# A change to a kernel

A Trainium2 kernel in raw Bass. Each change is traced through the code before it is run; then its result is given, and at the end why.

## The inputs

The reference program's inputs, by name, type and shape:

~~~text
L0_attn_T: float32 [1, 4096, 256]
L0_attn_norm_scale: float32 [256]
L0_attn_in_w: float32 [512, 256]
L0_attn_in_b: float32 [512]
L0_attn_dw_w: float32 [256, 1, 3]
L0_attn_dw_b: float32 [256]
L0_attn_pw_w: float32 [256, 256]
L0_attn_pw_b: float32 [256]
L0_attn_f_win: float32 [64, 256]
L0_attn_f_wout: float32 [256, 64]
L0_attn_f_logA: float32 [64]
L0_attn_f_B: float32 [64]
L0_attn_f_C: float32 [64]
L0_attn_f_logdt: float32 []
L0_attn_b_win: float32 [64, 256]
L0_attn_b_wout: float32 [256, 64]
L0_attn_b_logA: float32 [64]
L0_attn_b_B: float32 [64]
L0_attn_b_C: float32 [64]
L0_attn_b_logdt: float32 []
L0_attn_out_w: float32 [256, 256]
L0_attn_out_b: float32 [256]
L0_ffn_Wg: float32 [256, 8]
L0_ffn_W11: float32 [8, 256, 512]
L0_ffn_W12: float32 [8, 256, 512]
L0_ffn_W2: float32 [8, 512, 256]
~~~

## The kernel

This version passes the check below. Parts that the changes do not touch are left out, as marked.

~~~python
from contextlib import ExitStack
import concourse.bass as bass
from concourse import mybir
F32 = mybir.dt.float32
F32R = mybir.dt.float32r
I32 = mybir.dt.int32
U32 = mybir.dt.uint32
BF16 = mybir.dt.bfloat16
ALU = mybir.AluOpType
ACT = mybir.ActivationFunctionType
AX = mybir.AxisListType
P = 128
L, D = 4096, 256
E, I, TOPK = 8, 512, 2
N = 64
DC, IC = D // P, I // P
NT = L // P
G = 4
CH = G * P
NCH = NT // G
ET = L * TOPK // P + E - 1
NQ = NT * TOPK
QB = 16
NQB = NQ // QB
ROWS = L + P
XG = 4
LN_EPS, RMS_EPS, SUM_EPS, A_EPS = 1e-5, 1e-6, 1e-8, 1e-6
C_NS, C_INB, C_DWW, C_DWB, C_PWB, C_LOGA, C_B, C_C, C_LOGDT = 0, 2, 6, 12, 14, 16, 17, 18, 19
NCOLS = 20
def build(nc, x, wg, w11, w12, w2, in_x, in_gate, pw, wint, woutt, out_wt, out_b, cols, out):
    ctx = ExitStack()
    with ctx:
        def sb(name, shape, dt=F32):
            return ctx.enter_context(nc.sbuf_tensor(name, shape, dt))
        def sem(name):
            return ctx.enter_context(nc.semaphore(name))
        xn_dram = nc.dram_tensor("xn_rows", [ROWS, D], F32, kind="Internal").ap()
        x1_dram = nc.dram_tensor("x1_rows", [ROWS, D], F32, kind="Internal").ap()
        gates_dram = nc.dram_tensor("gate_rows", [P * NT, E], F32, kind="Internal").ap()
        w11_lo_dram = nc.dram_tensor("w11_lo_rows", [P, E * DC * I], F32, kind="Internal").ap()
        w12_lo_dram = nc.dram_tensor("w12_lo_rows", [P, E * DC * I], F32, kind="Internal").ap()
        w2_lo_dram = nc.dram_tensor("w2_lo_rows", [P, E * IC * D], F32, kind="Internal").ap()
        w11_hi = sb("w11_hi", [P, E * DC, I], F32R)
        w12_hi = sb("w12_hi", [P, E * DC, I], F32R)
        with nc.sbuf_tensor("x_all", [P, NT, D], F32) as x_all:
            pass
        w2_raw = x_all[:]
        w2_hi = sb("w2_hi", [P, E * IC, D], F32R)
        wg_sb = sb("wg_sb", [P, DC, E])
        in_sb = sb("in_sb", [P, 2, DC * D])
# ... lines 51 to 60 left out
        before = sb("before", [P, P], BF16)[:]
# ... lines 62 to 70 left out
        ABAR, BBAR, UB, EXPA, DT, AA, ADT, DEN, RDEN, FRAC, ONE, UALL = range(12)
        with nc.sbuf_tensor("seq", [P, DC, L + 8], F32) as seq, nc.sbuf_tensor("gate", [P, DC, L], F32) as gate:
            pass
        lo_place = sb("w11_lo", [P, E * DC * I + DC * 8], F32R)
        w11_lo = lo_place[:, 0:E * DC * I].rearrange("p (k i) -> p k i", i=I)
        w12_lo = sb("w12_lo", [P, E * DC, I], F32R)[:]
        w11_raw = seq[:].rearrange("p h l -> p (h l)")[:, 0:E * DC * I].rearrange("p (k i) -> p k i", i=I)
        w12_raw = gate[:].rearrange("p h l -> p (h l)").rearrange("p (k i) -> p k i", i=I)
        with nc.sbuf_tensor("states", [P, 2, CH], F32) as states:
# ... lines 80 to 82 left out
        with nc.sbuf_tensor("work", [P, 7168], F32) as work:
# ... lines 84 to 90 left out
        lo2_place = sb("w2_lo", [P, 2 * IC * D + 8], F32R)
        w2_lo = lo2_place[:, 0:2 * IC * D].rearrange("p (c d) -> p c d", d=D)
# ... lines 93 to 97 left out
        tile_ends = sb("tile_ends", [P, E], I32)
# ... lines 99 to 123 left out
        W = CH + 2
# ... lines 125 to 144 left out
        def route_buffers(flat):
            tables = flat[:, 0:256].rearrange("p (t e) -> p t e", e=E), flat[:, 256:512].rearrange("p (t e) -> p t e", e=E).bitcast(U32)
            onehot = flat[:, 512:768].bitcast(BF16).rearrange("p (k t e) -> p k t e", k=TOPK, e=E)
            chosen = flat[:, 768:896].bitcast(BF16).rearrange("p (t e) -> p t e", e=E)
            return *tables, onehot, chosen, flat[:, 896:1024]
        route_mem = [route_buffers(a) for a in (work[:, 0:1024], in_sb[:].rearrange("p a n -> p (a n)"))]
        at_e = part(1024, NT, E)
        picked = part(1280, TOPK, NT, E)
# ... lines 153 to 162 left out
        zeros = states[:, 0, 0:D]
        w2_stage = [in_sb[:, h, :] for h in range(2)]
        bank = [ctx.enter_context(nc.psum_tensor(f"bank{k}", [P, 512], F32)) for k in range(8)]
        ps_t = bank[0:2]
        ps_p = bank[2:6]
        ps_l = bank[6]
        ps_u = bank[7]
        ps_x, ps_f = bank[0], bank[1]
        ps_t1, ps_u1 = [bank[0:2], [bank[3], bank[6]]], [bank[7], bank[2]]
        ps_g, ps_v = bank[2:4], bank[4:6]
        s_cols, s_setw, s_wg, s_attw = (sem(n) for n in ("s_cols", "s_setw", "s_wg", "s_attw"))
        s_w2 = [sem(f"s_w2_{b}") for b in range(2)]
        hi2_ready, lo2_ready, w2_lo_in = sem("hi2_ready"), sem("lo2_ready"), sem("w2_lo_in")
        w2_lo_out = [sem(f"w2_lo_out{b}") for b in range(2)]
        tap_ready, m_done, m_step, m_ready, lo_step, xlo_ready = (sem(n) for n in ("tap_ready", "m_done", "m_step", "m_ready", "lo_step", "xlo_ready"))
        pool_const, const_ready = sem("pool_const"), sem("const_ready")
        ssm_exp, ssm_step, wct_done, wct_ready = (sem(n) for n in ("ssm_exp", "ssm_step", "wct_done", "wct_ready"))
        pads_out = sem("pads_out")
        w11_in, w12_in = sem("w11_in"), sem("w12_in")
        x_all_in = [sem(f"x_all_in{k}") for k in range(NCH)]
        colsum_done, wg_ready = sem("colsum_done"), sem("wg_ready")
        hi11_ready, hi12_ready, lo11_ready, lo12_ready, lo_out, lo_in, xt_step = (sem(n) for n in ("hi11_ready", "hi12_ready", "lo11_ready", "lo12_ready", "lo_out", "lo_in", "xt_step"))
        x1_out = sem("x1_out")
        x_in = [sem(f"x_in{b}") for b in range(2)]
        x_out = [sem(f"x_out{b}") for b in range(2)]
        xn_out = [sem(f"xn_out{b}") for b in range(2)]
        ln_step, mv_ready, rstd_step, rstd_ready, norm_ready = (sem(n) for n in ("ln_step", "mv_ready", "rstd_step", "rstd_ready", "norm_ready"))
        tr_done, xnt_ready, logits_done, logits_copied = (sem(n) for n in ("tr_done", "xnt_ready", "logits_done", "logits_copied"))
        neg_mean, t_step = sem("neg_mean"), sem("t_step")
        kept, t_ready, res_step, res_ready = (sem(n) for n in ("kept", "t_ready", "res_step", "res_ready"))
        proj_done, xz_ready, states_in = sem("proj_done"), sem("xz_ready"), sem("states_in")
        u_done, u_ready, fwd_done = (sem(n) for n in ("u_done", "u_ready", "fwd_done"))
        bwd_done, y_done, yg_ready, o_done, x2_ready = (sem(n) for n in ("bwd_done", "y_done", "yg_ready", "o_done", "x2_ready"))
        route_step, route_exp, ranks_done, chosen_ready, order_ready, below_max, oh_ready, inv_used, inv_done, slots_ready, tiles_ready = (
            sem(n) for n in ("route_step", "route_exp", "ranks_done", "chosen_ready", "order_ready", "below_max", "oh_ready", "inv_used", "inv_done", "slots_ready", "tiles_ready"))
        gates_ready, gates_out, x_rstd = sem("gates_ready"), sem("gates_out"), sem("x_rstd")
        gates_here = [sem(f"gates_here{p}") for p in range(XG)]
        xg_in = [sem(f"xg_in{p}") for p in range(XG)]
        xg_tr, xt_ready, g_done, v_done, sg_ready, f_step, f_ready = (sem(n) for n in ("xg_tr", "xt_ready", "g_done", "v_done", "sg_ready", "f_step", "f_ready"))
        f_tr, ft_hi_ready, ft_ready, ye_done, ye_ready, added = (sem(n) for n in ("f_tr", "ft_hi_ready", "ft_ready", "ye_done", "ye_ready", "added"))
        block = ctx.enter_context(nc.Block())
        def rows(dram, c):
            return dram[bass.ds(c * CH, CH), :].rearrange("(j p) d -> p j d", p=P)
        GATHERS = [(ET - p + XG - 1) // XG for p in range(XG)]
        MIN_TILES = L * TOPK // P // E
        def load_up(q, j, e):
            k = slice(j * DC, (j + 1) * DC)
            q.dma_start(w11_raw[:, k, :], w11[bass.ds(e, 1)].rearrange("e (c p) i -> p (e c) i", p=P)).then_inc(w11_in, 16)
            q.dma_start(w12_raw[:, k, :], w12[bass.ds(e, 1)].rearrange("e (c p) i -> p (e c) i", p=P)).then_inc(w12_in, 16)
        def load_down(q, e):
            for h in range(2):
                q.dma_start(w2_stage[h].rearrange("p (c d) -> p c d", d=D),
                            w2[bass.ds(e, 1)].rearrange("e (c p) d -> p (e c) d", p=P)[:, 2 * h:2 * h + 2, :]).then_inc(s_w2[h], 16)
        def expert_of_slot(q, j):
            return q.value_load(order[0:1, j:j + 1].bitcast(I32), min_val=0, max_val=E - 1)
        @block.sync
        def _(sp):
            def load_x(k):
                sp.dma_start(x_all[:, k * G:(k + 1) * G, :], rows(x, k)).then_inc(x_all_in[k], 16)
            load_x(0)
            sp.dma_start(wg_sb[:], wg.rearrange("(c p) e -> p c e", p=P)).then_inc(s_wg, 16)
            for k in range(1, NCH):
# ... lines 225 to 227 left out
            sp.dma_start(woutt_sb, woutt).then_inc(s_setw, 16)
            sp.dma_start(x1_dram[0:L, :].rearrange("(p t) d -> p (t d)", p=P), x.rearrange("(p t) d -> p (t d)", p=P)).then_inc(x1_out, 16)
            sp.wait_ge(const_ready, 1)
            for dram in (xn_dram, x1_dram, out):
                sp.dma_start(dram[L:ROWS, :], zeros).then_inc(pads_out, 16)
            for k in range(NCH):
                sp.wait_ge(norm_ready, k + 1)
                sp.dma_start(rows(xn_dram, k), xn[k % 2]).then_inc(xn_out[k % 2], 16)
            sp.wait_ge(order_ready, 1)
            e = expert_of_slot(sp, 0)
            load_up(sp, 0, e)
            load_down(sp, e)
            def store_gates(r):
                sp.wait_ge(gates_ready, r + 1)
                sp.dma_start(gates_dram.rearrange("(p t) e -> p (t e)", p=P), logits[:].rearrange("p t e -> p (t e)")).then_inc(gates_out, 16)
            def load_w2_lo(r):
                for j in range(E):
                    b = j % 2
                    if j == 0:
                        sp.wait_ge(tiles_ready, r + 1)
                    if r == 0:
                        for h in range(2):
                            sp.wait_ge(w2_lo_out[h], 16 * (j + 1))
                    if j >= 2:
                        used = sp.value_load(tile_ends[0:1, j - 2:j - 1], min_val=0, max_val=ET) + (r * ET + 1)
                        sp.wait_ge(ye_done, used)
                    if 16 * j + E * 16 * r > 0:
                        sp.wait_ge(w2_lo_in, 16 * j + E * 16 * r)
                    sp.dma_start(w2_lo[:, b * IC:(b + 1) * IC, :].bitcast(F32).rearrange("p c d -> p (c d)"),
                                 w2_lo_dram[:, j * IC * D:(j + 1) * IC * D]).then_inc(w2_lo_in, 16)
                sp.wait_ge(w2_lo_in, E * 16 * (r + 1))
            store_gates(0)
            load_w2_lo(0)
            sp.dma_start(inx_sb, in_x.rearrange("(c p) n -> p c n", p=P)).then_inc(s_attw, 16)
            sp.dma_start(ing_sb, in_gate.rearrange("(c p) n -> p c n", p=P)).then_inc(s_attw, 16)
            sp.dma_start(outw_sb[:], out_wt.rearrange("(c p) n -> p c n", p=P)).then_inc(s_attw, 16)
            sp.dma_start(outb_sb[:], out_b.to_broadcast([P, D])).then_inc(s_attw, 16)
            sp.wait_ge(added, 16 * ET)
            for b in range(2):
                sp.dma_start(xin[b], rows(x1_dram, b)).then_inc(x_in[b], 16)
            with sp.Fori(0, NCH // 2 - 1) as j:
                for b in range(2):
# ... lines 270 to 289 left out
                store_x2(i, i % 2, NCH - 1 - i, None)
            for b in range(2):
                sp.wait_ge(xn_out[b], 16 * NCH)
                sp.wait_ge(x_out[b], 16 * (NCH // 2))
            sp.wait_ge(states_in, NCH)
            sp.dma_start(w11_lo.bitcast(F32).rearrange("p k i -> p (k i)"), w11_lo_dram).then_inc(lo_in, 16)
            sp.wait_ge(yg_ready, NCH)
            sp.dma_start(w12_lo.bitcast(F32).rearrange("p k i -> p (k i)"), w12_lo_dram).then_inc(lo_in, 16)
            store_gates(1)
            load_w2_lo(1)
            sp.wait_ge(pads_out, 48)
            for b in range(2):
                sp.wait_ge(x_out[b], 16 * (NCH // 2))
                sp.wait_ge(xn_out[b], 16 * NCH)
            sp.wait_ge(added, 2 * 16 * ET)
        @block.gpsimd
        def _(pool):
            step = 0
            def link(ins):
                nonlocal step
                step += 1
                ins.then_inc(pool_const, 1)
                pool.wait_ge(pool_const, step)
# ... lines 313 to 329 left out
            def rsqrt_x(k, b):
                pool.wait_ge(mv_ready, k + 1)
                here = slice(k * G, (k + 1) * G)
                nc.gpsimd.tensor_scalar(vars_[:, b, 1, :], mv[:, b, :, 0], -1.0, None, ALU.mult)
                nc.gpsimd.tensor_tensor(vars_[:, b, 0, :], mv[:, b, :, 1], ln_eps[:], ALU.add).then_inc(rstd_step, 1)
# ... lines 335 to 338 left out
            def rsqrt_ln(k, b):
                pool.wait_ge(mv_ready, k + 1)
                nc.gpsimd.tensor_tensor(vars_[:, b, 0, :], mv[:, b, :, 1], ln_eps[:], ALU.add).then_inc(rstd_step, 1)
                pool.wait_ge(rstd_step, k + 1)
                nc.gpsimd.tensor_tensor(rstd[:, b, 0, :], vars_[:, b, 0, :], neg_half[:], ALU.pow).then_inc(rstd_ready, 1)
            def rsqrt_rms(i, b):
# ... lines 345 to 351 left out
                pool.wait_ge(kept, i * 2 + 1)
                nc.gpsimd.tensor_tensor(x1_rstd[:, bass.ds(i * G, G)], vars_[:, b, 0, :], neg_half[:], ALU.pow).then_inc(kept, 1)
            def residual(i, m, b):
                pool.wait_ge(t_ready, i + 1)
# ... lines 356 to 361 left out
            def experts(r):
                base = r * ET
                def gather(t):
                    if t >= XG:
                        pool.wait_ge(xg_tr, t + (base + 1 - XG))
                    nc.gpsimd.indirect_dma_start(xg[t % XG], None, xn_dram,
                                                 bass.IndirectOffsetOnAxis(ap=idx_i[:, t:t + 1], axis=0)).then_inc(xg_in[t % XG], 16)
                def gather_gates(t):
                    nc.gpsimd.indirect_dma_start(gates_in[:, t % XG * E:(t % XG + 1) * E], None, gates_dram,
                                                 bass.IndirectOffsetOnAxis(ap=idx_g[:, t:t + 1], axis=0)).then_inc(gates_here[t % XG], 16)
                def scatter(t):
                    pool.wait_ge(ye_ready, t + (base + 1))
                    if t + base == 0:
                        pool.wait_ge(x1_out, 16)
                    if t + base > 0:
                        pool.wait_ge(added, 16 * (t + base))
                    nc.gpsimd.indirect_dma_start(x1_dram if r == 0 else out, bass.IndirectOffsetOnAxis(ap=idx_i[:, t:t + 1], axis=0), yb[t % 2], None,
                                                 compute_op=ALU.add).then_inc(added, 16)
                pool.wait_ge(slots_ready, r + 1)
                for b in range(2):
                    pool.wait_ge(xn_out[b], 16 * (NCH // 2) * (r + 1))
                pool.wait_ge(pads_out, 48)
                if r == 1:
                    for b in range(2):
                        pool.wait_ge(x_out[b], 16 * (NCH // 2))
                for t in range(XG):
                    gather(t)
                pool.wait_ge(gates_out, 16 * (r + 1))
                for t in range(XG):
                    gather_gates(t)
                for t in range(ET):
                    if t >= 3:
                        scatter(t - 3)
                    if t + XG < ET:
                        gather(t + XG)
                    if t >= 3:
                        if t + 1 >= XG and t + 1 < ET:
                            gather_gates(t + 1)
                for t in range(ET - 3, ET):
                    scatter(t)
# ... lines 402 to 418 left out
        def _(act):
# ... lines 420 to 425 left out
            def rows_t(k, b):
                act.wait_ge(tr_done, k + 1)
                for h in range(DC):
                    last = nc.scalar.activation(xnt[b][:, h, :], ps_t[h][:], ACT.Copy)
                last.then_inc(xnt_ready, 1)
            def logits_out(n, c):
                act.wait_ge(logits_done, n + 1)
                nc.scalar.activation(logits[:, bass.ds(c * G, G), :].rearrange("p t e -> p (t e)"), ps_l[:, 0:G * E], ACT.Copy).then_inc(logits_copied, 1)
            def load_table(function):
                nc.scalar.activation(table[:], ssm[:, ONE:ONE + 1], function)
            def high_up(j):
                k = slice(j * DC, (j + 1) * DC)
                act.wait_ge(w11_in, 16 * (j + 1))
                nc.scalar.activation(w11_hi[:, k, :], w11_raw[:, k, :], ACT.Copy).then_inc(hi11_ready, 1)
            def high_value(j):
                k = slice(j * DC, (j + 1) * DC)
                act.wait_ge(w12_in, 16 * (j + 1))
                nc.scalar.activation(w12_hi[:, k, :], w12_raw[:, k, :], ACT.Copy).then_inc(hi12_ready, 1)
            def high_down(j):
                for h in range(2):
                    k = slice(j * IC + 2 * h, j * IC + 2 * h + 2)
                    act.wait_ge(s_w2[h], 16 * (j + 1))
                    nc.scalar.activation(w2_hi[:, k, :].rearrange("p c d -> p (c d)"), w2_stage[h], ACT.Copy).then_inc(hi2_ready, 1)
            def store_low(j):
                for h in range(2):
                    act.wait_ge(lo2_ready, 2 * j + h + 1)
                    at_ = (j * IC + 2 * h) * D
                    act.dma_start(w2_lo_dram[:, at_:at_ + 2 * D], w2_stage[h]).then_inc(w2_lo_out[h], 16)
                k = slice(j * DC, (j + 1) * DC)
                for ready, lo, dram in ((lo11_ready, w11_lo, w11_lo_dram), (lo12_ready, w12_lo, w12_lo_dram)):
                    act.wait_ge(ready, j + 1)
                    act.dma_start(dram[:, j * DC * I:(j + 1) * DC * I], lo[:, k, :].bitcast(F32).rearrange("p k i -> p (k i)")).then_inc(lo_out, 16)
            def weights_step(t):
                j, s = t // MIN_TILES + 1, t % MIN_TILES
                if t == 0:
                    store_low(0)
                if j < E:
                    if s == 0:
                        load_up(act, j, expert_of_slot(act, j))
                    if s == 1:
                        for h in range(2):
                            act.wait_ge(w2_lo_out[h], 16 * j)
                        load_down(act, expert_of_slot(act, j))
                    if s == 3:
                        high_up(j)
                    if s == 4:
                        high_value(j)
                    if s == 5:
                        high_down(j)
                    if s == 7:
                        store_low(j)
            def router_exp(r):
                act.wait_ge(below_max, r + 1)
                nc.scalar.activation(logits[:].rearrange("p t e -> p (t e)"), logits[:].rearrange("p t e -> p (t e)"), ACT.Exp).then_inc(route_exp, 1)
                load_table(ACT.Sigmoid)
            def experts(r):
                base = r * ET
                def hidden_high(t, p):
                    act.wait_ge(f_tr, t + (base + 1))
                    if not (isinstance(t, int) and t < 2):
                        act.wait_ge(ye_done, t + base)
                    nc.scalar.activation(ft_hi[p].rearrange("p c k -> p (c k)"), ps_f[:], ACT.Copy).then_inc(ft_hi_ready, 1)
                def output(t, h, q):
                    act.wait_ge(ye_done, t + (base + 2))
                    act.wait_ge(gates_here[q], (h + (r * GATHERS[q] + 1)) * 16)
                    if not (isinstance(t, int) and t < 2):
                        act.wait_ge(added, t * 16 + 16 * (base - 1))
                    both = act.value_load(eid[0:1, bass.ds(t + 2, 1)], min_val=0, max_val=E * E - 1)
                    j = (both >> (E - 1).bit_length()).with_bounds(min_val=0, max_val=E - 1)
                    e = act.value_load(order[0:1, bass.ds(j, 1)].bitcast(I32), min_val=0, max_val=E - 1)
                    nc.scalar.activation(yb[q % 2], ps_u[:, 0:D], ACT.Copy, scale=gates_in[:, bass.ds(e + q * E, 1)]).then_inc(ye_ready, 1)
                def tile(t, h, q):
                    p = q % 2
                    early = t if isinstance(t, int) else ET
                    act.wait_ge(g_done, t + (base + 1))
                    if early > 1:
                        act.wait_ge(f_step, t + (base - 1))
                    nc.scalar.activation(sg[p], ps_g[p][:], ACT.Sigmoid).then_inc(sg_ready, 1)
                    if early > 0:
                        hidden_high(t - 1, 1 - p)
                    if early > 1:
                        output(t - 2, h + (q - 2) // XG, (q - 2) % XG)
                act.wait_ge(slots_ready, r + 1)
                act.wait_ge(tiles_ready, r + 1)
                unrolled = ET if r == 0 else XG
                for t in range(unrolled):
                    tile(t, t // XG, t % XG)
                    if r == 0:
                        weights_step(t)
                if r == 1:
                    with act.Fori(0, ET // XG - 1) as h:
                        for q in range(XG):
                            tile(h * XG + (q + XG), h + 1, q)
                    for t in range(ET // XG * XG, ET):
                        tile(t, t // XG, t % XG)
                hidden_high(ET - 1, (ET - 1) % 2)
                for t in range(ET - 2, ET):
                    output(t, t // XG, t % XG)
            def apply_x(k, b):
                act.wait_ge(rstd_ready, k + 1)
                if k >= 2:
                    act.wait_ge(xn_out[b], 16 * (k // 2))
                for t in range(k * G, (k + 1) * G):
                    last = nc.scalar.activation(xn[b][:, t % G, :], x_all[:, t, :], ACT.Identity, scale=x1_rstd[:, t:t + 1], bias=x1_mean[:, t:t + 1])
                last.then_inc(norm_ready, 1)
            for k in range(NCH):
                rows_t(k, k % 2)
                if k > 0:
                    logits_out(k - 1, k - 1)
                    apply_x(k - 1, (k - 1) % 2)
            logits_out(NCH - 1, NCH - 1)
            apply_x(NCH - 1, (NCH - 1) % 2)
            router_exp(0)
            high_up(0)
            high_value(0)
            high_down(0)
            experts(0)
            def rows_high(i, b):
                act.wait_ge(tr_done, i + (NCH + 1))
                if not (isinstance(i, int) and i < 2):
                    act.wait_ge(u_done, i - 1)
                for h in range(DC):
                    last = nc.scalar.activation(xt1_hi[b][:, h, 1:CH + 1], ps_t1[b][h][:], ACT.Copy)
                last.then_inc(xnt_ready, 1)
            def gate_out(i):
                for jc in range(DC):
                    act.wait_ge(proj_done, i * DC + (jc + 1))
                    nc.scalar.activation(gate[:, jc, bass.ds(i * CH, CH)], ps_p[2 + jc][:], ACT.Sigmoid,
                                         bias=col[:, C_INB + DC + jc:C_INB + DC + jc + 1]).then_inc(xz_ready, 1)
            for i in range(2):
# ... lines 556 to 562 left out
            def take_states(i, b, c):
                nc.scalar.activation(states[:, b, :], seq[:, 0, bass.ds(c * CH + 1, CH)], ACT.Copy).then_inc(states_in, 1)
            def norm_t(i, m, b, c):
                if not (isinstance(i, int) and i < 2):
                    act.wait_ge(res_step, i - 1)
                act.wait_ge(x_in[b], m * 16 + 16 * (NCH // 2 + 1))
                for t in range(G):
                    last = nc.scalar.activation(t_rows[b][:, t, :], xin[b][:, t, :], ACT.Identity, bias=x1_mean[:, bass.ds(c * G + t, 1)])
                last.then_inc(t_step, 1)
                act.wait_ge(t_step, i + 1)
# ... lines 573 to 575 left out
            def states_ahead(i, b, c):
                act.wait_ge(y_done, i - 1)
                act.wait_ge(bwd_done, i + 1)
                take_states(i, b, c)
# ... lines 580 to 607 left out
        def _(dve):
            def chain(sem_, start):
                at = [start]
                def link(ins, wait=True):
                    at[0] += 1
                    ins.then_inc(sem_, 1)
                    if wait:
                        dve.wait_ge(sem_, at[0])
                return link, at
# ... lines 617 to 631 left out
            def rows_of(b):
                return lambda t: xin[b][:, t, :]
# ... lines 634 to 642 left out
            def ln_apply(k, b, src, which=0):
                dve.wait_ge(rstd_ready, k + 1)
                for t in range(G):
                    last = nc.vector.tensor_scalar(xn[b][:, t, :], src(t), mv[:, b, t, 0:1], rstd[:, b, which, t:t + 1], ALU.subtract, ALU.mult)
                last.then_inc(norm_ready, 1)
# ... lines 648 to 663 left out
            def router(r):
# ... lines 665 to 671 left out
                else:
                    nc.vector.tensor_tensor(lg, lg, vals[:, :, 0:1].to_broadcast([P, NT, E]), ALU.subtract).then_inc(below_max, 1)
                shift, tiles, sorted_, first, first_e, ends, past = (small[:, at_:at_ + E] for at_ in (0, 8, 17, 25, 33, 41, 49))
                pairs = small[:, 64:128].rearrange("p (j e) -> p j e", e=E)
# ... lines 676 to 716 left out
                link(nc.vector.tensor_scalar(past, ends, -1.0 / P, None, ALU.mult))
                nc.vector.tensor_scalar(tile_ends[:], ends, 1.0 / P, None, ALU.mult)
                link(nc.vector.tensor_tensor(past_end, place_row[:, 0:ET, 0:1].to_broadcast([P, ET, E - 1]),
                                             past[:, 0:E - 1].unsqueeze(1).to_broadcast([P, ET, E - 1]), ALU.is_le))
# ... lines 721 to 731 left out
                link(nc.vector.tensor_scalar(pad, inv_p, 1.0, float(NT), ALU.max, ALU.mult))
                nc.vector.scalar_tensor_tensor(idx_g[:], inv_t, float(-NT), pad, ALU.add, ALU.add).then_inc(tiles_ready, 1)
            def gates(r):
                vals, top_e, onehot, chosen, sums = route_mem[r]
                lg = logits[:]
                total, of_top, divisor, share = (sums[:, k * NT:(k + 1) * NT] for k in range(4))
                dve.wait_ge(route_exp, r + 1)
                link(nc.vector.reduce_sum(total, lg, AX.X))
                link(nc.vector.tensor_tensor(lg, lg, chosen, ALU.mult))
                link(nc.vector.reduce_sum(of_top, lg, AX.X))
                link(nc.vector.scalar_tensor_tensor(divisor, total, SUM_EPS, of_top, ALU.mult, ALU.add))
                link(nc.vector.reciprocal(share, divisor))
                nc.vector.scalar_tensor_tensor(lg, lg, 0.5, share.unsqueeze(2).to_broadcast([P, NT, E]), ALU.mult, ALU.mult).then_inc(gates_ready, 1)
            def low_up(j):
                k = slice(j * DC, (j + 1) * DC)
                dve.wait_ge(hi11_ready, j + 1)
                nc.vector.tensor_tensor(w11_lo[:, k, :], w11_raw[:, k, :], w11_hi[:, k, :].bitcast(F32), ALU.subtract).then_inc(lo11_ready, 1)
            def low_value(j):
                k = slice(j * DC, (j + 1) * DC)
                dve.wait_ge(hi12_ready, j + 1)
                nc.vector.tensor_tensor(w12_lo[:, k, :], w12_raw[:, k, :], w12_hi[:, k, :].bitcast(F32), ALU.subtract).then_inc(lo12_ready, 1)
            def low_down(j):
                for h in range(2):
                    k = slice(j * IC + 2 * h, j * IC + 2 * h + 2)
                    dve.wait_ge(hi2_ready, 2 * j + h + 1)
                    nc.vector.tensor_tensor(w2_stage[h], w2_stage[h], w2_hi[:, k, :].bitcast(F32).rearrange("p c d -> p (c d)"),
                                            ALU.subtract).then_inc(lo2_ready, 1)
            def weights_step(t):
                j, s = t // MIN_TILES + 1, t % MIN_TILES
                if j < E:
                    if s == 4:
                        low_up(j)
                    if s == 5:
                        low_value(j)
                    if s == 6:
                        low_down(j)
            def experts(r):
                base = r * ET
                def rows_in(t, p):
                    dve.wait_ge(xg_tr, t + (base + 1))
                    hi, lo = (a[p].rearrange("p c k -> p (c k)") for a in (xt_hi, xt_lo))
                    nc.vector.tensor_copy(hi, ps_x[:, 0:D]).then_inc(xt_step, 1)
                    dve.wait_ge(xt_step, t + (base + 1))
                    nc.vector.tensor_tensor(lo, ps_x[:, 0:D], hi.bitcast(F32), ALU.subtract).then_inc(xt_ready, 1)
                def hidden_low(t, p):
                    dve.wait_ge(ft_hi_ready, t + (base + 1))
                    hi, lo = (a[p].rearrange("p c k -> p (c k)") for a in (ft_hi, ft_lo))
                    nc.vector.tensor_tensor(lo, ps_f[:], hi.bitcast(F32), ALU.subtract).then_inc(ft_ready, 1)
                def tile(t, p, first=False, last=False):
                    dve.wait_ge(sg_ready, t + (base + 1))
                    nc.vector.tensor_tensor(sg[p], sg[p], ps_g[p][:], ALU.mult).then_inc(f_step, 1)
                    if not last:
                        rows_in(t + 1, 1 - p)
                    if not first:
                        hidden_low(t - 1, 1 - p)
                    dve.wait_ge(f_step, t + (base + 1))
                    dve.wait_ge(v_done, t + (base + 1))
                    nc.vector.tensor_tensor(fu[p], sg[p], ps_v[p][:], ALU.mult).then_inc(f_ready, 1)
                if r == 0:
                    low_up(0)
                    low_value(0)
                    dve.wait_ge(pads_out, 48)
                    rows_in(0, 0)
                    low_down(0)
                    gates(0)
                    for t in range(ET):
                        tile(t, t % 2, first=(t == 0), last=(t == ET - 1))
                        weights_step(t)
                else:
                    rows_in(0, 0)
                    gates(1)
                    tile(0, 0, first=True)
                    with dve.Fori(0, ET // 2 - 1) as h:
                        tile(h * 2 + 1, 1)
                        tile(h * 2 + 2, 0)
                    tile(ET - 2, 1)
                    tile(ET - 1, 0, last=True)
                hidden_low(ET - 1, 0)
            def stats_x(k, b):
                dve.wait_ge(x_all_in[k], 16)
                if k >= 2:
                    dve.wait_ge(rstd_ready, k - 1)
                ln_stats(k, b, lambda t: x_all[:, k * G + t, :])
# ... lines 815 to 835 left out
            def stats_x1(i, m, b):
                dve.wait_ge(x_in[b], m * 16 + 16)
                ln_stats(i + NCH, b, rows_of(b))
            def norm_x1(i, b):
                dve.wait_ge(tr_done, i + (NCH - 1))
                ln_apply(i + NCH, b, rows_of(b), 1)
# ... lines 842 to 857 left out
            def take_u(c, b):
                dve.wait_ge(u_done, c + 1)
                nc.vector.tensor_scalar(seq[:, 0, bass.ds(c * CH + 1, CH)], ps_u1[b][:], v(UALL), v(BBAR), ALU.add, ALU.mult).then_inc(u_ready, 1)
            def scan_forward(c):
                here = seq[0:N, 0, bass.ds(c * CH + 1, CH)]
                dve.wait_ge(u_ready, c + 1)
                dve.wait_ge(fwd_done, c + 1)
                nc.vector.tensor_tensor_scan(here, ssm[0:N, ABAR:ABAR + 1].to_broadcast([N, CH]), here,
                                             seq[0:N, 0, bass.ds(c * CH, 1)], ALU.mult, ALU.add).then_inc(fwd_done, 1)
            dve.wait_ge(lo_out, 32 * E)
            nc.vector.memset(seq[:, 0, 0:DC], 0.0).then_inc(fwd_done, 1)
            dve.wait_ge(s_attw, 64)
# ... lines 870 to 876 left out
            nc.vector.tensor_tensor(bias_in[:, :, 3], bias_in[:, :, 3], col[:, C_DWB:C_DWB + DC], ALU.add).then_inc(tap_ready, 1)
            dve.wait_ge(ye_done, ET + 1)
            dve.wait_ge(m_done, 1)
            ns = [col[:, C_NS + c:C_NS + c + 1] for c in range(DC)]
# ... lines 881 to 918 left out
            def scan_backward(i, b):
                dve.wait_ge(states_in, i + 1)
                dve.wait_ge(bwd_done, i + 1)
                back = states[N:P, b, ::-1]
                nc.vector.tensor_tensor_scan(back, ssm[N:P, ABAR:ABAR + 1].to_broadcast([N, CH]), back,
                                             states[N:P, 1 - b, 0:1], ALU.mult, ALU.add).then_inc(bwd_done, 1)
            def gate_y(i, c):
                dve.wait_ge(y_done, i + 1)
                for h in range(DC):
                    last = nc.vector.tensor_tensor(mix[:, h, :], gate[:, h, bass.ds(c * CH, CH)], ps_p[h][:], ALU.mult)
                last.then_inc(yg_ready, 1)
            def add_mixer(i, b):
                dve.wait_ge(res_ready, i + 1)
                dve.wait_ge(o_done, i + 1)
                for h in range(2):
                    half = x2[b][:, 2 * h:2 * h + 2, :].rearrange("p t d -> p (t d)")
                    last = nc.vector.tensor_tensor(half, half, ps_p[2 + h][:], ALU.add)
                last.then_inc(x2_ready, 1)
            def stats_x2(i, b):
                dve.wait_ge(x2_ready, i + 1)
                ln_stats(i + 2 * NCH, b, x2_of(b))
            def x2_of(b):
                return lambda t: x2[b][:, t, :]
            def norm_x2(i, m, b):
                dve.wait_ge(tr_done, i + (2 * NCH - 1))
                dve.wait_ge(xn_out[b], m * 16 + 16 * (NCH // 2))
                ln_apply(i + 2 * NCH, b, x2_of(b))
# ... lines 946 to 971 left out
        def _(pe):
# ... lines 973 to 999 left out
            def center():
                pe.wait_ge(s_wg, 16)
                for h in range(DC):
                    last = nc.tensor.matmul(ps_u[:, 2 * NT * E - E:], ones_f, wg_sb[:, h, :], start=(h == 0), stop=(h == DC - 1))
                last.then_inc(colsum_done, 1)
# ... lines 1005 to 1012 left out
            def ranks(r, t0, t1, count):
                chosen = route_mem[r][3]
                pe.wait_ge(chosen_ready, count)
                for t in range(t0, t1):
                    mm = nc.tensor.matmul(ps_u[:, t * E:(t + 1) * E], before, chosen[:, t, :], start=(t == 0), stop=False)
                    if r == 0 and t == 0:
                        mm.then_inc(ye_done, 1)
                    n = NT - t
                    mm = nc.tensor.matmul(ps_u[:, (t + 1) * E:(NT + 1) * E].rearrange("p (n e) -> p n e", e=E), ones, chosen[:, t:t + 1, :].to_broadcast([P, n, E]),
# ... lines 1022 to 1032 left out
            def experts(r):
                base = r * ET
                def rows_in(h, p):
                    pe.wait_ge(xg_in[p], (h + (r * GATHERS[p] + 1)) * 16)
                    for c in range(DC):
                        last = nc.tensor.transpose(ps_x[:, c * P:(c + 1) * P], xg[p][:, c * P:(c + 1) * P], ident[:])
                    last.then_inc(xg_tr, 1)
# ... lines 1040 to 1054 left out
                def down(t, p, e):
                    pe.wait_ge(w2_lo_in, e * 16 + (16 + E * 16 * r))
                    if isinstance(t, int) and t == ET - 1:
                        pe.wait_ge(ft_ready, t + (base + 1))
                    if not (isinstance(t, int) and t == 0):
                        pe.wait_ge(ye_ready, t + base)
                    for c in range(IC):
                        hi = w2_hi[:, bass.ds(e * IC + c, 1), :].rearrange("p a d -> p (a d)")
                        lo = w2_lo[:, bass.ds((e & 1) * IC + c, 1), :].rearrange("p a d -> p (a d)")
                        parts = ((ft_hi, hi), (ft_hi, lo), (ft_lo, hi))
                        for n, (f, w) in enumerate(parts):
                            last = nc.tensor.matmul(ps_u[:, 0:D], f[p][:, c, :], w, start=(c == 0 and n == 0),
                                                    stop=(c == IC - 1 and n == len(parts) - 1))
                    last.then_inc(ye_done, 1)
                def experts_of(t):
                    both = pe.value_load(eid[0:1, bass.ds(t, 1)], min_val=0, max_val=E * E - 1)
                    return both & (E - 1), (both >> (E - 1).bit_length()).with_bounds(min_val=0, max_val=E - 1)
                def tile(t, h, q):
                    p = q % 2
                    e, e_before = experts_of(t)
                    early = t if isinstance(t, int) else ET
                    pe.wait_ge(xt_ready, t + (base + 1))
                    up(p, w11_hi, w11_lo, ps_g, e, g_done)
                    if early != ET - 1:
                        rows_in(h + (q + 1) // XG, (q + 1) % XG)
                    if early > 0:
                        hidden_in(t - 1, 1 - p)
                    up(p, w12_hi, w12_lo, ps_v, e, v_done)
                    if early > 1:
                        down(t - 2, p, e_before)
                pe.wait_ge(slots_ready, r + 1)
                pe.wait_ge(tiles_ready, r + 1)
                def weights(j):
                    if r == 0:
                        pe.wait_ge(lo11_ready, j + 1)
                        pe.wait_ge(lo12_ready, j + 1)
                if r == 1:
                    pe.wait_ge(lo_in, 32)
                turn = 2 * XG
                rows_in(0, 0)
                weights(0)
                for t in range(turn):
                    tile(t, t // XG, t % XG)
                with pe.Fori(0, E - 1) as j:
                    weights(j + 1)
# ... lines 1100 to 1224 left out
def kernel(**inputs):
# ... lines 1226 to 1244 left out
    ins = [nc.dram_tensor(k, v.shape, mybir.dt.from_np(v.dtype), kind="ExternalInput").ap() for k, v in arrays.items()]
    out = nc.dram_tensor("out_rows", [ROWS, D], F32, kind="ExternalOutput").ap()
# ... lines 1247 to 1250 left out
~~~

## The check

Each version is built for the chip and then run in the instruction-level simulator with its race detector on. The run must end, and the outputs must be finite and agree with the reference within bounds. A version can fail by a data race, a semaphore race, a deadlock, NaN or inf, wrong values, a read of memory that it has not written, or a refusal by the build. The simulator fills memory that was never written with NaN and refuses most reads of bytes that still belong to an earlier tile.

## Change 1, to the kernel above

~~~diff
--- before.py
+++ after.py
@@ -171,9 +171,9 @@
         ps_t1, ps_u1 = [bank[0:2], [bank[3], bank[6]]], [bank[7], bank[2]]
         ps_g, ps_v = bank[2:4], bank[4:6]
         s_cols, s_setw, s_wg, s_attw = (sem(n) for n in ("s_cols", "s_setw", "s_wg", "s_attw"))
-        s_w2 = [sem(f"s_w2_{b}") for b in range(2)]
+        w2_in, staged = sem("w2_in"), sem("staged")
         hi2_ready, lo2_ready, w2_lo_in = sem("hi2_ready"), sem("lo2_ready"), sem("w2_lo_in")
-        w2_lo_out = [sem(f"w2_lo_out{b}") for b in range(2)]
+        w2_lo_out = sem("w2_lo_out")
         tap_ready, m_done, m_step, m_ready, lo_step, xlo_ready = (sem(n) for n in ("tap_ready", "m_done", "m_step", "m_ready", "lo_step", "xlo_ready"))
         pool_const, const_ready = sem("pool_const"), sem("const_ready")
         ssm_exp, ssm_step, wct_done, wct_ready = (sem(n) for n in ("ssm_exp", "ssm_step", "wct_done", "wct_ready"))
@@ -209,10 +209,12 @@
             k = slice(j * DC, (j + 1) * DC)
             q.dma_start(w11_raw[:, k, :], w11[bass.ds(e, 1)].rearrange("e (c p) i -> p (e c) i", p=P)).then_inc(w11_in, 16)
             q.dma_start(w12_raw[:, k, :], w12[bass.ds(e, 1)].rearrange("e (c p) i -> p (e c) i", p=P)).then_inc(w12_in, 16)
-        def load_down(q, e):
-            for h in range(2):
-                q.dma_start(w2_stage[h].rearrange("p (c d) -> p c d", d=D),
-                            w2[bass.ds(e, 1)].rearrange("e (c p) d -> p (e c) d", p=P)[:, 2 * h:2 * h + 2, :]).then_inc(s_w2[h], 16)
+        def load_down(q, j, e):
+            q.dma_start(w2_hi[:, j * IC:(j + 1) * IC, :].bitcast(F32), w2[bass.ds(e, 1)].rearrange("e (c p) d -> p (e c) d", p=P)).then_inc(w2_in, 16)
+        def load_slot(q, j):
+            e = expert_of_slot(q, j)
+            load_up(q, j, e)
+            load_down(q, j, e)
         def expert_of_slot(q, j):
             return q.value_load(order[0:1, j:j + 1].bitcast(I32), min_val=0, max_val=E - 1)
         @block.sync
@@ -234,30 +236,38 @@
                 sp.wait_ge(norm_ready, k + 1)
                 sp.dma_start(rows(xn_dram, k), xn[k % 2]).then_inc(xn_out[k % 2], 16)
             sp.wait_ge(order_ready, 1)
-            e = expert_of_slot(sp, 0)
-            load_up(sp, 0, e)
-            load_down(sp, e)
+            load_slot(sp, 0)
             def store_gates(r):
                 sp.wait_ge(gates_ready, r + 1)
                 sp.dma_start(gates_dram.rearrange("(p t) e -> p (t e)", p=P), logits[:].rearrange("p t e -> p (t e)")).then_inc(gates_out, 16)
-            def load_w2_lo(r):
-                for j in range(E):
-                    b = j % 2
-                    if j == 0:
-                        sp.wait_ge(tiles_ready, r + 1)
-                    if r == 0:
-                        for h in range(2):
-                            sp.wait_ge(w2_lo_out[h], 16 * (j + 1))
-                    if j >= 2:
-                        used = sp.value_load(tile_ends[0:1, j - 2:j - 1], min_val=0, max_val=ET) + (r * ET + 1)
-                        sp.wait_ge(ye_done, used)
-                    if 16 * j + E * 16 * r > 0:
-                        sp.wait_ge(w2_lo_in, 16 * j + E * 16 * r)
-                    sp.dma_start(w2_lo[:, b * IC:(b + 1) * IC, :].bitcast(F32).rearrange("p c d -> p (c d)"),
-                                 w2_lo_dram[:, j * IC * D:(j + 1) * IC * D]).then_inc(w2_lo_in, 16)
-                sp.wait_ge(w2_lo_in, E * 16 * (r + 1))
+            def load_w2_lo(r, j):
+                b = j % 2
+                if j == 0:
+                    sp.wait_ge(tiles_ready, r + 1)
+                if r == 0:
+                    sp.wait_ge(w2_lo_out, 16 * (j + 1))
+                if j >= 2:
+                    used = sp.value_load(tile_ends[0:1, j - 2:j - 1], min_val=0, max_val=ET) + (r * ET + 1)
+                    sp.wait_ge(ye_done, used)
+                if 16 * j + E * 16 * r > 0:
+                    sp.wait_ge(w2_lo_in, 16 * j + E * 16 * r)
+                sp.dma_start(w2_lo[:, b * IC:(b + 1) * IC, :].bitcast(F32).rearrange("p c d -> p (c d)"),
+                             w2_lo_dram[:, j * IC * D:(j + 1) * IC * D]).then_inc(w2_lo_in, 16)
+            def store_up_lo(j):
+                k = slice(j * DC, (j + 1) * DC)
+                for ready, lo, dram in ((lo11_ready, w11_lo, w11_lo_dram), (lo12_ready, w12_lo, w12_lo_dram)):
+                    sp.wait_ge(ready, DC * (j + 1))
+                    sp.dma_start(dram[:, j * DC * I:(j + 1) * DC * I], lo[:, k, :].bitcast(F32).rearrange("p k i -> p (k i)")).then_inc(lo_out, 16)
             store_gates(0)
-            load_w2_lo(0)
+            load_w2_lo(0, 0)
+            for j in range(1, E):
+                sp.wait_ge(ye_done, j + 1)
+                load_slot(sp, j)
+            store_up_lo(0)
+            for j in range(1, E):
+                load_w2_lo(0, j)
+                store_up_lo(j)
+            sp.wait_ge(w2_lo_in, E * 16)
             sp.dma_start(inx_sb, in_x.rearrange("(c p) n -> p c n", p=P)).then_inc(s_attw, 16)
             sp.dma_start(ing_sb, in_gate.rearrange("(c p) n -> p c n", p=P)).then_inc(s_attw, 16)
             sp.dma_start(outw_sb[:], out_wt.rearrange("(c p) n -> p c n", p=P)).then_inc(s_attw, 16)
@@ -296,7 +306,9 @@
             sp.wait_ge(yg_ready, NCH)
             sp.dma_start(w12_lo.bitcast(F32).rearrange("p k i -> p (k i)"), w12_lo_dram).then_inc(lo_in, 16)
             store_gates(1)
-            load_w2_lo(1)
+            for j in range(E):
+                load_w2_lo(1, j)
+            sp.wait_ge(w2_lo_in, E * 16 * 2)
             sp.wait_ge(pads_out, 48)
             for b in range(2):
                 sp.wait_ge(x_out[b], 16 * (NCH // 2))
@@ -433,47 +445,36 @@
                 nc.scalar.activation(logits[:, bass.ds(c * G, G), :].rearrange("p t e -> p (t e)"), ps_l[:, 0:G * E], ACT.Copy).then_inc(logits_copied, 1)
             def load_table(function):
                 nc.scalar.activation(table[:], ssm[:, ONE:ONE + 1], function)
-            def high_up(j):
-                k = slice(j * DC, (j + 1) * DC)
+            def high_up(j, c):
                 act.wait_ge(w11_in, 16 * (j + 1))
-                nc.scalar.activation(w11_hi[:, k, :], w11_raw[:, k, :], ACT.Copy).then_inc(hi11_ready, 1)
-            def high_value(j):
-                k = slice(j * DC, (j + 1) * DC)
+                nc.scalar.activation(w11_hi[:, j * DC + c, :], w11_raw[:, j * DC + c, :], ACT.Copy).then_inc(hi11_ready, 1)
+            def high_value(j, c):
                 act.wait_ge(w12_in, 16 * (j + 1))
-                nc.scalar.activation(w12_hi[:, k, :], w12_raw[:, k, :], ACT.Copy).then_inc(hi12_ready, 1)
-            def high_down(j):
-                for h in range(2):
-                    k = slice(j * IC + 2 * h, j * IC + 2 * h + 2)
-                    act.wait_ge(s_w2[h], 16 * (j + 1))
-                    nc.scalar.activation(w2_hi[:, k, :].rearrange("p c d -> p (c d)"), w2_stage[h], ACT.Copy).then_inc(hi2_ready, 1)
+                nc.scalar.activation(w12_hi[:, j * DC + c, :], w12_raw[:, j * DC + c, :], ACT.Copy).then_inc(hi12_ready, 1)
+            def high_down(j, h):
+                at_ = w2_hi[:, j * IC + 2 * h:j * IC + 2 * h + 2, :].rearrange("p c d -> p (c d)")
+                act.wait_ge(w2_in, 16 * (j + 1))
+                if j > 0:
+                    act.wait_ge(w2_lo_out, 16 * j)
+                nc.scalar.activation(w2_stage[h], at_.bitcast(F32), ACT.Copy).then_inc(staged, 1)
+                act.wait_ge(staged, 2 * j + h + 1)
+                nc.scalar.activation(at_, w2_stage[h], ACT.Copy).then_inc(hi2_ready, 1)
             def store_low(j):
-                for h in range(2):
-                    act.wait_ge(lo2_ready, 2 * j + h + 1)
-                    at_ = (j * IC + 2 * h) * D
-                    act.dma_start(w2_lo_dram[:, at_:at_ + 2 * D], w2_stage[h]).then_inc(w2_lo_out[h], 16)
-                k = slice(j * DC, (j + 1) * DC)
-                for ready, lo, dram in ((lo11_ready, w11_lo, w11_lo_dram), (lo12_ready, w12_lo, w12_lo_dram)):
-                    act.wait_ge(ready, j + 1)
-                    act.dma_start(dram[:, j * DC * I:(j + 1) * DC * I], lo[:, k, :].bitcast(F32).rearrange("p k i -> p (k i)")).then_inc(lo_out, 16)
+                act.wait_ge(lo2_ready, 2 * j + 2)
+                act.dma_start(w2_lo_dram[:, j * IC * D:(j + 1) * IC * D], in_sb[:].rearrange("p h n -> p (h n)")).then_inc(w2_lo_out, 16)
             def weights_step(t):
                 j, s = t // MIN_TILES + 1, t % MIN_TILES
                 if t == 0:
                     store_low(0)
                 if j < E:
-                    if s == 0:
-                        load_up(act, j, expert_of_slot(act, j))
-                    if s == 1:
-                        for h in range(2):
-                            act.wait_ge(w2_lo_out[h], 16 * j)
-                        load_down(act, expert_of_slot(act, j))
-                    if s == 3:
-                        high_up(j)
-                    if s == 4:
-                        high_value(j)
-                    if s == 5:
-                        high_down(j)
-                    if s == 7:
-                        store_low(j)
+                    if s in (1, 2):
+                        high_up(j, s - 1)
+                    if s in (3, 4):
+                        high_value(j, s - 3)
+                    if s in (5, 6):
+                        high_down(j, s - 5)
+                if s == 0 and 2 <= j <= E:
+                    store_low(j - 1)
             def router_exp(r):
                 act.wait_ge(below_max, r + 1)
                 nc.scalar.activation(logits[:].rearrange("p t e -> p (t e)"), logits[:].rearrange("p t e -> p (t e)"), ACT.Exp).then_inc(route_exp, 1)
@@ -536,9 +537,9 @@
             logits_out(NCH - 1, NCH - 1)
             apply_x(NCH - 1, (NCH - 1) % 2)
             router_exp(0)
-            high_up(0)
-            high_value(0)
-            high_down(0)
+            for high in (high_up, high_value, high_down):
+                for c in range(2):
+                    high(0, c)
             experts(0)
             def rows_high(i, b):
                 act.wait_ge(tr_done, i + (NCH + 1))
@@ -742,29 +743,25 @@
                 link(nc.vector.scalar_tensor_tensor(divisor, total, SUM_EPS, of_top, ALU.mult, ALU.add))
                 link(nc.vector.reciprocal(share, divisor))
                 nc.vector.scalar_tensor_tensor(lg, lg, 0.5, share.unsqueeze(2).to_broadcast([P, NT, E]), ALU.mult, ALU.mult).then_inc(gates_ready, 1)
-            def low_up(j):
-                k = slice(j * DC, (j + 1) * DC)
-                dve.wait_ge(hi11_ready, j + 1)
-                nc.vector.tensor_tensor(w11_lo[:, k, :], w11_raw[:, k, :], w11_hi[:, k, :].bitcast(F32), ALU.subtract).then_inc(lo11_ready, 1)
-            def low_value(j):
-                k = slice(j * DC, (j + 1) * DC)
-                dve.wait_ge(hi12_ready, j + 1)
-                nc.vector.tensor_tensor(w12_lo[:, k, :], w12_raw[:, k, :], w12_hi[:, k, :].bitcast(F32), ALU.subtract).then_inc(lo12_ready, 1)
-            def low_down(j):
-                for h in range(2):
-                    k = slice(j * IC + 2 * h, j * IC + 2 * h + 2)
-                    dve.wait_ge(hi2_ready, 2 * j + h + 1)
-                    nc.vector.tensor_tensor(w2_stage[h], w2_stage[h], w2_hi[:, k, :].bitcast(F32).rearrange("p c d -> p (c d)"),
-                                            ALU.subtract).then_inc(lo2_ready, 1)
+            def low_up(j, c):
+                dve.wait_ge(hi11_ready, DC * j + c + 1)
+                nc.vector.tensor_tensor(w11_lo[:, j * DC + c, :], w11_raw[:, j * DC + c, :], w11_hi[:, j * DC + c, :].bitcast(F32), ALU.subtract).then_inc(lo11_ready, 1)
+            def low_value(j, c):
+                dve.wait_ge(hi12_ready, DC * j + c + 1)
+                nc.vector.tensor_tensor(w12_lo[:, j * DC + c, :], w12_raw[:, j * DC + c, :], w12_hi[:, j * DC + c, :].bitcast(F32), ALU.subtract).then_inc(lo12_ready, 1)
+            def low_down(j, h):
+                dve.wait_ge(hi2_ready, 2 * j + h + 1)
+                nc.vector.tensor_tensor(w2_stage[h], w2_stage[h], w2_hi[:, j * IC + 2 * h:j * IC + 2 * h + 2, :].bitcast(F32).rearrange("p c d -> p (c d)"),
+                                        ALU.subtract).then_inc(lo2_ready, 1)
             def weights_step(t):
                 j, s = t // MIN_TILES + 1, t % MIN_TILES
                 if j < E:
-                    if s == 4:
-                        low_up(j)
-                    if s == 5:
-                        low_value(j)
-                    if s == 6:
-                        low_down(j)
+                    if s in (2, 3):
+                        low_up(j, s - 2)
+                    if s in (4, 5):
+                        low_value(j, s - 4)
+                    if s in (6, 7):
+                        low_down(j, s - 6)
             def experts(r):
                 base = r * ET
                 def rows_in(t, p):
@@ -788,11 +785,14 @@
                     dve.wait_ge(v_done, t + (base + 1))
                     nc.vector.tensor_tensor(fu[p], sg[p], ps_v[p][:], ALU.mult).then_inc(f_ready, 1)
                 if r == 0:
-                    low_up(0)
-                    low_value(0)
+                    for c in range(DC):
+                        low_up(0, c)
+                    for c in range(DC):
+                        low_value(0, c)
                     dve.wait_ge(pads_out, 48)
                     rows_in(0, 0)
-                    low_down(0)
+                    for h in range(2):
+                        low_down(0, h)
                     gates(0)
                     for t in range(ET):
                         tile(t, t % 2, first=(t == 0), last=(t == ET - 1))
@@ -1086,8 +1086,8 @@
                 pe.wait_ge(tiles_ready, r + 1)
                 def weights(j):
                     if r == 0:
-                        pe.wait_ge(lo11_ready, j + 1)
-                        pe.wait_ge(lo12_ready, j + 1)
+                        pe.wait_ge(lo11_ready, DC * (j + 1))
+                        pe.wait_ge(lo12_ready, DC * (j + 1))
                 if r == 1:
                     pe.wait_ge(lo_in, 32)
                 turn = 2 * XG
~~~

### Trace

1. The hunks, in order.
   - Semaphores: `s_w2[2]` becomes `w2_in` and `staged`; `w2_lo_out[2]` becomes a single `w2_lo_out`.
   - `load_down` now does one DMA straight into `w2_hi` slot j (viewed as F32), raising `w2_in`. `load_slot` bundles the up loads and the down load.
   - SP: `load_slot(sp, 0)`; `load_w2_lo(r, j)` is per slot; new `store_up_lo`; new loop `sp.wait_ge(ye_done, j + 1)` then `load_slot(sp, j)` for j = 1..7. Round 1 calls `load_w2_lo(1, j)` eight times.
   - ACT: `high_up/high_value/high_down` work on halves; `high_down` copies raw to `w2_stage[h]`, then rounds back into `w2_hi`. `store_low` is one DMA. The loads leave ACT's `weights_step`.
   - DVE: `low_*` on halves, at steps 2 to 7. PE: `lo11_ready` and `lo12_ready` thresholds are multiplied by DC.

2. Constants: NT = 32, ET = 71, MIN_TILES = 8, DC = 2, IC = 4. One w2 slot is 4·256·4 = 4096 bytes per partition. `in_sb` is 2·512·4 = 4096 bytes, so the single `store_low` DMA covers exactly one slot: 1024 words against `IC * D` = 1024.

3. Does the raw w2 load hit live bytes? `x_all` is released by its `with` before `w2_hi` is allocated, and both are 32 KiB per partition, so they may share an address. SP issues `load_slot(sp, 0)` after its loop over `norm_ready, k + 1` up to 8, so every `apply_x` has finished reading `x_all`. DVE's statistics precede those through `mv_ready` and `rstd_ready`. The PE transposes precede `rows_t` on ACT through `tr_done`. Later slots come later still on SP, so this is closed by the `norm_ready` wait.

4. Is `w2_stage` safe between slots? `high_down(j, h)` waits `w2_in, 16 * (j + 1)` and, for j > 0, `w2_lo_out, 16 * j`, so the previous store has read `in_sb`. Within a half, `staged` reaches 2j + h + 1 before the rounding copy reads the stage. DVE subtracts after `hi2_ready` 2j + h + 1, and the store waits `lo2_ready` 2j + 2. Only one store is in flight at a time, since slot j + 1's store needs `high_down(j + 1)`. Merging `w2_lo_out` is sound.

5. Operands: the DMA views `w2_hi` as F32, so both sides are F32 and no cast is asked of SP. The ACT copies are SBUF to SBUF. The subtraction into `w11_lo` may be in place over `w11_raw`, element for element, and the same halves are used on both sides. Nothing illegal appears.

6. Counts: `hi11_ready` rises by 2 per slot. Slot 1's first half is ACT's at t = 1 and gives 3; DVE's `low_up(1, 0)` at t = 2 waits 2·1 + 0 + 1 = 3. PE's `weights(1)` waits 4, met by DVE at t = 3 for up and t = 5 for value. `lo_out` gets 32 per slot, 256 in all, which equals `32 * E`. `DC * (j + 1)` multiplies a loop value on PE; nothing printed shows that the builder refuses it.

7. Can the new SP order hang? SP stores gates, loads w2_lo slot 0 after `store_low(0)` at t = 0, then waits `ye_done` 2. The rank matmul gives 1 and `down(0)` in PE tile 2 gives 2. Meanwhile ACT at t = 1 blocks in `high_up(1, 0)` on `w11_in` 32, after it has issued sigmoid 1 and `hidden_high(0)`. PE tile 2 needs `xt_ready` 3 from DVE tile 1, which needs only `sg_ready` 2. The printed waits of `down(0)` need `w2_lo_in` 16. So `down(0)` runs, `ye_done` reaches 2, and slot 1 loads. `up` and `hidden_in` are partly left out.
   - Last trip: `ye_done` 8 comes from `down(6)` in PE tile 8. The sorted order's code is not fully shown, but if the largest expert is first it owns at least 8 tiles, so tile 6 is slot 0. PE's `weights(1)` before tile 8 needs DVE through t = 5, and these waits do not loop. No deadlock is found.

8. Can waits on the load semaphores be met by the wrong DMA? ACT waits `w11_in` 16·(j + 1), `w12_in` 16·(j + 1) and `w2_in` 16·(j + 1), one threshold per slot. These are sure to work only if slot j + 1's DMA is issued behind ACT's wait for slot j, or once slot j's DMA is known to have landed. Previously ACT issued `load_up` for slot j at s = 0 and waited for it at s = 3 and 4, before the next issue at the following s = 0. For w2 there was a semaphore per half and the same spacing.

9. The new spacing is SP's `ye_done, j + 1`. Slot 1 is issued after `ye_done` 2. Slot 2 is issued after `ye_done` 3, which is `down(1)` in PE tile 3. `down(1)` waits `ye_ready` 1, which is ACT `output(0)` inside ACT tile 2, after `weights_step(1)`. At t = 1 ACT has passed `w11_in` 32, so `w11_in` is ordered for this one pair. ACT's `high_value(1, 0)`, with its wait `w12_in` 32, sits at t = 3, and `high_down(1, 0)`, with `w2_in` 32, sits at t = 5. Neither precedes `output(0)`. So slot 2's w12 and w2 DMAs may be issued while slot 1's are outstanding.

10. For `w11_in` the next pair fails too. Slot 3 is issued after `ye_done` 4 (`down(2)` in PE tile 4, needing `output(1)` in ACT tile 3). ACT waits `w11_in` 48 for slot 2 only at t = 9. By then all seven loads may have been issued: the last needs `ye_done` 8, from PE tile 8. Up to six slots' increments share each semaphore with waits at intermediate values.

11. Does the SP queue's order close it? The Trainium skill's "DMA: Bandwidth & Descriptors" says that completion is not FIFO per issuing engine, that up to 16 engines each post +1 on their own, and that with two DMAs in flight on one semaphore a wait for 16·(k + 1) can pass before DMA k has landed, since the later one's early completions fill the count. So w12 slot 1 at 12 increments plus slot 2 at 4 meets `w12_in` 32. No other printed line waits for `w12_in` or `w2_in` on SP between the issues. The suspicion stands.

12. A consequence is that `high_value(1, 0)` could read `w12_raw` bytes whose DMA has not landed, which is also an unordered data access. The root is the ambiguous wait, and the increments of slot 2 are unordered with ACT's wait for slot 1.

13. Remaining places: `load_w2_lo(0, j)` still waits for the earlier `w2_lo_in` count before issuing. `store_up_lo` only reads bytes that DVE finished, and its `lo_out` is waited for only at the full 256. In round 1, `load_w2_lo(1, j)` keeps the old waits.

14. Weighing: aliasing, staging, counts and progress close on printed lines. The load semaphores do not close: `w12_in` and `w2_in` from slot 2 on, and `w11_in` from slot 3 on, have several DMAs in flight under intermediate waits, whatever the timing. The forecast is a semaphore race, first at slot 1's `w12_in` or `w2_in` wait against slot 2's load, with a data race on the raw weights as the less likely label.

Verdict before the run: it fails with a semaphore race (chance of passing: 10 in 100).

### Result

The version failed with a semaphore race.

~~~text
SemaphoreRace: Activation (I-2688) waits for semaphore $124 w12_in >= 32, which can be met by SP (I-122) (incremented it to 32) and also by SP (I-139) (incremented it to 48): on hardware the wait may pass after either.
~~~

## Trying a fix

Steps 8 to 11 found this. In the message, SP (I-122) is slot 1's w12 load, raising `w12_in` to 32, and SP (I-139) is slot 2's, raising it to 48; Activation's wait for 32 may pass on a mix. `load_slot` must hold each later load until the earlier ones land, for `w11_in` and `w2_in` too.

~~~diff
--- before.py
+++ after.py
@@ -213,4 +213,7 @@
             q.dma_start(w2_hi[:, j * IC:(j + 1) * IC, :].bitcast(F32), w2[bass.ds(e, 1)].rearrange("e (c p) d -> p (e c) d", p=P)).then_inc(w2_in, 16)
         def load_slot(q, j):
+            if j > 0:
+                for landed in (w11_in, w12_in, w2_in):
+                    q.wait_ge(landed, 16 * j)
             e = expert_of_slot(q, j)
             load_up(q, j, e)
~~~

SP now issues slot j only after all three semaphores reach 16 * j, so each later increment is ordered after those that an ACT wait counts. Slot 0 supplies 16 for j = 1, and seven more loads follow. The new waits need only DMAs that SP has already issued, so they close no cycle; no semaphore or memory is added. The remaining risk is a second fault in the new stores or the part-hidden tile order. A pass is likely. Chance of passing: 87 in 100.

The patched version passed the check.

The pass confirms that the three waits order the loads and hang nothing in the simulator; the patched version was not run on a chip. The `w11_in` and `w2_in` waits were not tested alone. This cures the fault, but gives up overlap between slots: a load also waits for the previous slot's three DMAs. The cause's "must hold each later load" is too strong: one semaphore per slot would also do.

## Why change 1 failed

An increment that a wait for at least a count did not count is safe when it is ordered after that wait, or after the increments that the wait counted; between DMAs whose landing the waiter does not yet know, as here, it races when it is ordered after neither. The Trainium skill's "DMA: Bandwidth & Descriptors" gives the reason: with two DMAs in flight on one semaphore, the later one's early completions can fill the count.

The passing kernel had the first kind of order: ACT issued `load_up` for a slot at s == 0 and waited for it at s == 3 and 4, before its next issue.

The trace in hindsight. The forecast was right. Steps 9 to 11 decided it, and their counts hold: `output(0)` precedes `high_value(1, 0)` at t = 3, and 16 + 12 + 4 = 32. One overstatement: step 14 says several DMAs are in flight "whatever the timing"; the code only leaves them unordered, and slot 1 may have landed before slot 2 is issued. Step 7's "needs only `sg_ready` 2" leaves out that DVE's `rows_in(2)` also waits for `xg_tr` 3; PE tile 1 raises it before tile 2, so the step's conclusion stands.

The failing run settles `w12_in`. The `w11_in` and `w2_in` doubts of steps 9 and 10 follow the same arithmetic, but no message names them; the patched version orders all three, and so also removes the early read of step 12.

Step 3's shared address rests on the allocator's placement, which nothing printed shows; its PE order, and step 7's sorted order and its unseen `up` and `hidden_in`, rest on left-out lines.

To carry over. When DMA issues move to another queue or earlier, check each wait for less than a shared completion semaphore's full total: a DMA that the wait does not count must not be issued before the awaited count has been reached, by a wait that the issuing queue makes or is ordered behind. Otherwise the DMAs need separate semaphores, or a single wait for their full total, as `lo_out` has at `32 * E`.
